# A change to a kernel

A Trainium2 kernel in Tile for eight cores. Each change is traced through the code before it is run; then its result is given, and at the end why.

## The reference

~~~python
import numpy as np
import jax
import jax.numpy as jnp
def _softmax(x, axis=-1):
    return jax.nn.softmax(x, axis=axis)
def _gelu(x):
    return jax.nn.gelu(x, approximate=True)
def _silu(x):
    return jax.nn.silu(x)
def _sigmoid(x):
    return jax.nn.sigmoid(x)
def _layernorm(x, axis=-1, eps=1e-05):
    m = jnp.mean(x, axis=axis, keepdims=True)
    v = jnp.var(x, axis=axis, keepdims=True)
    return (x - m) / jnp.sqrt(v + eps)
def _scatter_add(tgt, idx, src, axis=0):
    return tgt.at[idx].add(src)
def _segment_sum(src, seg, n):
    return jax.ops.segment_sum(src, seg, n)
kernel_name = 'mk_seq_postln_d1_jaxref_r4_46268c'
def setup_float32(seed: int=0):
    np.random.seed(seed)
    _w = jnp.asarray
    def _L0_attn_setup():
        import jax, jax.numpy as jnp
        import numpy as np
        N_HEADS = 16
        def _alibi_causal_mask(T, n_heads, dtype):
            slopes = (1.0 / jnp.power(2.0, jnp.arange(1, n_heads + 1, dtype=dtype)))[:, None, None]
            idx = jnp.arange(T)
            rel = (idx[None, :] - idx[:, None]).astype(dtype)
            alibi = jnp.tril(rel)
            causal = jnp.where(idx[None, :] > idx[:, None], -jnp.inf, 0.0).astype(dtype)
            return (alibi + causal)[None, :, :] * slopes
        key = jax.random.key(0)
        ks = jax.random.split(key, 5)
        B, T, C = (2, 512, 256)
        scale = 0.02
        return {'x': jax.random.normal(ks[0], (B, T, C), dtype=jnp.float32), 'W_attn': jax.random.normal(ks[1], (C, 3 * C), dtype=jnp.float32) * scale, 'b_attn': jax.random.normal(ks[2], (3 * C,), dtype=jnp.float32) * scale, 'W_proj': jax.random.normal(ks[3], (C, C), dtype=jnp.float32) * scale, 'b_proj': jax.random.normal(ks[4], (C,), dtype=jnp.float32) * scale}
    _L0_attn_in = _L0_attn_setup()
    def _L0_ffn_setup():
        import jax, jax.numpy as jnp
        import numpy as np
        D_IN, D_HID = (256, 1024)
        def _ternary(key, shape):
            return jax.random.randint(key, shape, -1, 2).astype(jnp.float32)
        def _tlin(x, w, s):
            return jnp.einsum('bsi,oi->bso', x, w) * s
        key = jax.random.key(0)
        ks = jax.random.split(key, 12)
        inv = lambda fan: 1.0 / np.sqrt(fan).astype(np.float32)
        return {'x': jax.random.normal(ks[0], (4, 512, D_IN), dtype=jnp.float32), 'w1_w': _ternary(ks[1], (D_HID, D_IN)), 'w1_s': jax.random.uniform(ks[2], (D_HID,), dtype=jnp.float32) * inv(D_IN), 'w2_w': _ternary(ks[3], (D_HID, D_IN)), 'w2_s': jax.random.uniform(ks[4], (D_HID,), dtype=jnp.float32) * inv(D_IN), 'h1_w': _ternary(ks[5], (D_HID, D_HID)), 'h1_s': jax.random.uniform(ks[6], (D_HID,), dtype=jnp.float32) * inv(D_HID), 'h2_w': _ternary(ks[7], (D_HID, D_HID)), 'h2_s': jax.random.uniform(ks[8], (D_HID,), dtype=jnp.float32) * inv(D_HID), 'w3_w': _ternary(ks[9], (D_IN, D_HID)), 'w3_s': jax.random.uniform(ks[10], (D_IN,), dtype=jnp.float32) * inv(D_HID)}
    _L0_ffn_in = _L0_ffn_setup()
    _d = {'L0_attn_x': _L0_attn_in['x'], 'L0_attn_W_attn': _L0_attn_in['W_attn'], 'L0_attn_b_attn': _L0_attn_in['b_attn'], 'L0_attn_W_proj': _L0_attn_in['W_proj'], 'L0_attn_b_proj': _L0_attn_in['b_proj'], 'L0_ffn_w1_w': _L0_ffn_in['w1_w'], 'L0_ffn_w1_s': _L0_ffn_in['w1_s'], 'L0_ffn_w2_w': _L0_ffn_in['w2_w'], 'L0_ffn_w2_s': _L0_ffn_in['w2_s'], 'L0_ffn_h1_w': _L0_ffn_in['h1_w'], 'L0_ffn_h1_s': _L0_ffn_in['h1_s'], 'L0_ffn_h2_w': _L0_ffn_in['h2_w'], 'L0_ffn_h2_s': _L0_ffn_in['h2_s'], 'L0_ffn_w3_w': _L0_ffn_in['w3_w'], 'L0_ffn_w3_s': _L0_ffn_in['w3_s']}
    _x0 = _d['L0_attn_x']
    _d['L0_attn_x'] = jax.random.normal(jax.random.fold_in(jax.random.key(0), 1), (1, 4096, 256), dtype=_x0.dtype)
    del _x0
    return _d
def reference_float32(L0_attn_x, L0_attn_W_attn, L0_attn_b_attn, L0_attn_W_proj, L0_attn_b_proj, L0_ffn_w1_w, L0_ffn_w1_s, L0_ffn_w2_w, L0_ffn_w2_s, L0_ffn_h1_w, L0_ffn_h1_s, L0_ffn_h2_w, L0_ffn_h2_s, L0_ffn_w3_w, L0_ffn_w3_s):
    def _L0_attn_ref(x, W_attn, b_attn, W_proj, b_proj):
        import jax, jax.numpy as jnp
        import numpy as np
        N_HEADS = 16
        def _alibi_causal_mask(T, n_heads, dtype):
            slopes = (1.0 / jnp.power(2.0, jnp.arange(1, n_heads + 1, dtype=dtype)))[:, None, None]
            idx = jnp.arange(T)
            rel = (idx[None, :] - idx[:, None]).astype(dtype)
            alibi = jnp.tril(rel)
            causal = jnp.where(idx[None, :] > idx[:, None], -jnp.inf, 0.0).astype(dtype)
            return (alibi + causal)[None, :, :] * slopes
        B, T, C = x.shape
        H = N_HEADS
        D = C // H
        qkv = x @ W_attn + b_attn
        q, k, v = jnp.split(qkv, 3, axis=-1)
        q = q.reshape(B, T, H, D).transpose(0, 2, 1, 3)
        k = k.reshape(B, T, H, D).transpose(0, 2, 1, 3)
        v = v.reshape(B, T, H, D).transpose(0, 2, 1, 3)
        att = jnp.einsum('bhtd,bhsd->bhts', q, k) / jnp.sqrt(jnp.asarray(D, x.dtype))
        att = att + _alibi_causal_mask(T, H, x.dtype)[None]
        att = jax.nn.softmax(att, axis=-1)
        y = jnp.einsum('bhts,bhsd->bhtd', att, v)
        y = y.transpose(0, 2, 1, 3).reshape(B, T, C)
        return y @ W_proj + b_proj
    def _L0_ffn_ref(x, w1_w, w1_s, w2_w, w2_s, h1_w, h1_s, h2_w, h2_s, w3_w, w3_s):
        import jax, jax.numpy as jnp
        import numpy as np
        D_IN, D_HID = (256, 1024)
        def _ternary(key, shape):
            return jax.random.randint(key, shape, -1, 2).astype(jnp.float32)
        def _tlin(x, w, s):
            return jnp.einsum('bsi,oi->bso', x, w) * s
        h = jax.nn.silu(_tlin(x, w1_w, w1_s)) * _tlin(x, w2_w, w2_s)
        h = jax.nn.gelu(_tlin(h, h1_w, h1_s), approximate=False)
        h = jax.nn.gelu(_tlin(h, h2_w, h2_s), approximate=False)
        return _tlin(h, w3_w, w3_s)
    x = L0_attn_x
    x = _layernorm(x + _L0_attn_ref(x, L0_attn_W_attn, L0_attn_b_attn, L0_attn_W_proj, L0_attn_b_proj), axis=-1)
    x = _layernorm(x + _L0_ffn_ref(x, L0_ffn_w1_w, L0_ffn_w1_s, L0_ffn_w2_w, L0_ffn_w2_s, L0_ffn_h1_w, L0_ffn_h1_s, L0_ffn_h2_w, L0_ffn_h2_s, L0_ffn_w3_w, L0_ffn_w3_s), axis=-1)
    return x
_drawn_inputs = setup_float32
def setup_float32(seed=0):
    import zlib
    import numpy as np
    out = dict(_drawn_inputs(seed))
    spreads = {}
    factors = {'L0_attn_W_attn': 3.072,
     'L0_attn_b_attn': 7.598,
     'L0_attn_W_proj': 2.872,
     'L0_attn_b_proj': 2.899,
     'L0_ffn_w1_w': 8.0,
     'L0_ffn_w1_s': 8.0,
     'L0_ffn_w2_w': 8.0,
     'L0_ffn_w2_s': 8.0,
     'L0_ffn_h1_w': 8.0,
     'L0_ffn_h1_s': 8.0,
     'L0_ffn_h2_w': 8.0,
     'L0_ffn_h2_s': 8.0,
     'L0_ffn_w3_w': 8.0,
     'L0_ffn_w3_s': 8.0}
    for name, (base, spread) in spreads.items():
        noise = np.random.default_rng([zlib.crc32(name.encode()), seed]).standard_normal(out[name].shape)
        drawn = base * np.exp(spread * noise) if base else spread * noise
        out[name] = jnp.asarray(drawn.astype(out[name].dtype))
    for name, factor in factors.items():
        out[name] = (out[name] * factor).astype(out[name].dtype)
    return out
def setup_inputs():
    return {k: jnp.asarray(v).astype(jnp.bfloat16) for k, v in setup_float32(0).items()}
def reference(**inputs):
    out = reference_float32(**{k: v.astype(jnp.float32) for k, v in inputs.items()})
    return jax.tree.map(lambda v: v.astype(jnp.bfloat16), out)
~~~

## The kernel

This version passes the check below. Parts that the changes do not touch are left out, as marked.

~~~python
import contextlib
import ml_dtypes
import numpy as np
import concourse.bass as bass
import concourse.tile as tile
from concourse import mybir
BF = mybir.dt.bfloat16
F32 = mybir.dt.float32
ACT = mybir.ActivationFunctionType
ALU = mybir.AluOpType
T, C, H, D, HID = 4096, 256, 16, 16, 1024
NR = 8
# ... lines 13 to 15 left out
def _consts():
# ... lines 17 to 23 left out
    augq = np.zeros((128, 4, 512))
    kc = np.zeros((128, 8, 4))
    qc = np.zeros((NR, 128, 4))
    for g in range(4):
        for s in range(4):
# ... lines 29 to 34 left out
            augq[b : b + 2, g] = 1
            augq[b + 2, g] = -slope * ((i0 >> 4) << 4)
            augq[b + 3, g] = -slope * (i0 & 15)
# ... lines 38 to 48 left out
    bf = dict(ident=np.eye(128), mask=mask, augk=augk, augq=augq, sel=sel)
# ... lines 50 to 52 left out
def _head_banks(c, h):
    w = WIN[h]
    items = []
    for kb in range(8 * c + 8):
        a = max(0, 16 * (kb - 8 * c))
        b = 128 if w is None else min(128, 16 * (kb - 8 * c) + 16 + w // 8)
        if b > a:
            items.append((kb, a, b))
    wide = [x for x in items if x[0] < 8 * c]
    diag = {kb - 8 * c: (kb, a, b) for kb, a, b in items if kb >= 8 * c}
    order = (0, 1, 7, 2, 6, 3, 5, 4) if w is None else range(8)
    banks, cur, n = [], [], 0
    for kb, a, b in wide + [diag[t] for t in order]:
        if n + b - a > 512:
            banks.append((h, cur, n))
            cur, n = [], 0
        cur.append((kb, a, b, n))
        n += b - a
    banks.append((h, cur, n))
    return [(h, segs, n, [o for kb, a, b, o in segs if kb >= 8 * c]) for h, segs, n in banks]
def _runs(offs):
    offs = sorted(offs)
    runs = []
    while offs:
        best = [offs[0]]
        for o in offs[1:]:
            st = o - offs[0]
            r = [offs[0]]
            while r[-1] + st in offs:
                r.append(r[-1] + st)
            if len(r) > len(best):
                best = r
# ... lines 85 to 91 stand in the diff
        for s in range(4):
# ... lines 93 to 99 stand in the diff
        if o + st * ct <= 512:
            v = p[:, bi : bi + nb, o : o + st * ct]
            return v.rearrange("p b (k s) -> p b k s", s=st)[:, :, :, 0:16]
        lo = 512 - st * ct
        v = p[:, bi : bi + nb, lo:512]
        return v.rearrange("p b (k s) -> p b k s", s=st)[:, :, :, o - lo : o - lo + 16]
    x = ins["L0_attn_x"]
    out = outs[0]
    cst = {k: nc.inline_tensor(v, name="cst_" + k) for k, v in _consts().items()}
    with tc.tile_pool(name="per", bufs=1) as per:
        main = contextlib.ExitStack()
# ... lines 111 to 117 stand in the diff
        bcol = per.tile([128, 12], BF, name="bcol")
        bprow = per.tile([1, 256], BF, name="bprow")
        cprow = per.tile([1, 256], BF, name="cprow")
        wa = per.tile([128, 2, 768], BF, name="wa")
# ... lines 122 to 126 left out
        KT = per.tile([128, 4, T], BF, name="KT")
        QT = per.tile([128, 4, 512], BF, name="QT")
        V = per.tile([128, 32, 16, 18], BF, name="V")
        yT = per.tile([128, 4, 512], BF, name="yT")
        z32 = per.tile([128, 4, 256], F32, name="z32")
        zT = per.tile([128, 2, 512], BF, name="zT")
        w1T = per.tile([128, 2, HID], BF, name="w1T")
# ... lines 134 to 139 stand in the diff
        s3b = per.tile([128, 256], BF, name="s3b")
        res_e = per.tile([128, 770], BF, name="res_e")
        res_l = per.tile([128, 256], BF, name="res_l")
        sel = per.tile([128, 4, 128], BF, name="sel")
# ... lines 144 to 152 left out
        def open_pools(stack, p_bufs):
            return [
                stack.enter_context(p)
                for p in (
# ... lines 157 to 164 stand in the diff
        rot, small, ppool, sps, bgps, accps = open_pools(main, 6)
        xTs = {}
        def load_xT(sc):
            xTs[sc] = rot.tile([128, 2, 512], BF, name="xT", tag="xT", bufs=4)
            nc.sync.dma_start_transpose(out=xTs[sc][:], in_=xs[512 * sc : 512 * sc + 512, :])
# ... lines 170 to 173 left out
        def warm(k):
            ps = bgps.tile([128, 512], F32, name="bgw", tag="bg")
            for _ in range(k):
# ... lines 177 to 189 left out
        nc.sync.dma_start_transpose(out=xownT[:], in_=xownr[bass.ds(pid, 1)].rearrange("o q c -> (o q) c"))
# ... lines 191 to 193 left out
        nc.scalar.dma_start(out=augq[:, 0:1], in_=cst["augq"][:, 0:1, :])
        nc.sync.dma_start(out=qct[:], in_=cst["qc"][bass.ds(pid, 1)].rearrange("o p c -> (o p) c"))
        nc.sync.dma_start(out=mask[:], in_=cst["mask"][bass.ds(pid, 1)].rearrange("o p c -> (o p) c"))
        nc.scalar.dma_start(out=wa[:, :, 512:768], in_=wsrc[:, :, 512:768])
        nc.scalar.dma_start(out=augk[:, 1:4], in_=cst["augk"][:, 1:4, :])
        nc.scalar.dma_start(out=augq[:, 1:4], in_=cst["augq"][:, 1:4, :])
# ... lines 200 to 204 left out
        nc.sync.dma_start(out=xown[:], in_=xr[bass.ds(pid, 1)].rearrange("o u b c -> (o u) b c"))
# ... lines 206 to 214 left out
        nc.gpsimd.memset(V[:, 0:8, :, 16:17], 1.0)
        nc.gpsimd.memset(wp[:], 0.0)
        nc.gpsimd.memset(V[:, 8:32, :, 16:17], 1.0)
# ... lines 218 to 221 left out
        for q, nm in enumerate(("w1", "w2", "h1", "h2")):
# ... lines 223 to 226 left out
        for sc in range(4, 8):
            load_xT(sc)
        for nm, dst in (("w1", w1T), ("w2", w2T), ("h1", h1T), ("h2", h2T), ("w3", w3T)):
# ... lines 230 to 232 left out
            for q in range(0, rows, st):
                nc.sync.dma_start_transpose(out=dst[:, :, q : q + st], in_=wsrc[q : q + st, :])
        wkv = wk[:].rearrange("p k h d -> p k (h d)")
        wqv = wq[:].rearrange("p k h d -> p k (h d)")
        def k_evac(sc, g, ps):
            nc.vector.scalar_tensor_tensor(
                out=KT[:, g, 512 * sc : 512 * sc + 512], in0=ps, scalar=kc[:, sc, g : g + 1],
                in1=augk[:, g, :], op0=ALU.add, op1=ALU.add,
            )
        def u_K2(ch, g):
            def f():
                ps = sps.tile([128, 2, 512], F32, name="sc", tag="sc")
                for q in range(2):
                    for k in range(2):
                        nc.tensor.matmul(
                            ps[:, q, :], lhsT=wkv[:, k, 128 * g : 128 * g + 128], rhs=xTs[2 * ch + q][:, k, :],
                            start=(k == 0), stop=(k == 1),
                        )
                for q in range(2):
                    k_evac(2 * ch + q, g, ps[:, q, :])
            return 0.86, f, None
        def u_K(sc, g):
            def f():
                ps = bgps.tile([128, 512], F32, name="bg", tag="bg")
                for k in range(2):
                    nc.tensor.matmul(
                        ps[:], lhsT=wkv[:, k, 128 * g : 128 * g + 128], rhs=xTs[sc][:, k, :], start=(k == 0), stop=(k == 1)
                    )
                k_evac(sc, g, ps[:])
            return 0.45, f, None
        def u_V(sc):
            def f():
                ps = sps.tile([128, 4, 256], F32, name="scv", tag="sc")
                for b in range(4):
                    for k in range(2):
                        nc.tensor.matmul(
                            ps[:, b, :], lhsT=xTs[sc][:, k, 128 * b : 128 * b + 128], rhs=wa[:, k, 512:768],
                            start=(k == 0), stop=(k == 1),
# ... lines 271 to 277 stand in the diff
                    for k in range(2):
                        nc.tensor.matmul(
                            ps[:, b, :], lhsT=xTs[sc][:, k, 256 * hf + 128 * b : 256 * hf + 128 * b + 128],
# ... lines 281 to 287 stand in the diff
                ps = bgps.tile([128, 512], F32, name="bg", tag="bg")
                for k in range(2):
                    nc.tensor.matmul(
                        ps[:], lhsT=wqv[:, k, 128 * g : 128 * g + 128], rhs=xownT[:, k, :], start=(k == 0), stop=(k == 1)
                    )
                nc.vector.scalar_tensor_tensor(
                    out=QT[:, g, :], in0=ps[:], scalar=qc[:, g : g + 1], in1=augq[:, g, :], op0=ALU.add, op1=ALU.add
                )
            return 0.45, f, None
        def u_norm(col, src, n):
            box = []
            def f():
                sq = rot.tile([128, 4, 512], BF, name="sq", tag="sq", bufs=1)
                for gp in range(2):
                    v = src[:, 2 * gp : 2 * gp + 2, :]
                    nc.vector.tensor_tensor(out=sq[:, 2 * gp : 2 * gp + 2, :], in0=v, in1=v, op=ALU.mult)
                box.append(sq)
            def f2():
                ps = bgps.tile([128, 512], F32, name="bg", tag="bg")
                for g in range(4):
                    nc.tensor.matmul(ps[:], lhsT=sel[:, g, :], rhs=box[0][:, g, :], start=(g == 0), stop=(g == 3))
                nc.vector.tensor_reduce(out=nmx[:, col : col + 1], in_=ps[:], axis=mybir.AxisListType.X, op=ALU.max)
            return [(0.21, f, None), (1.05, f2, None)]
# ... lines 311 to 316 left out
        def u_consts():
            ps = bgps.tile([128, 256], F32, name="psk", tag="bg")
# ... lines 319 to 338 left out
        def u_proj(c):
            def f():
                ps = bgps.tile([128, 256], F32, name="psk", tag="bg")
                for g in range(4):
                    nc.tensor.matmul(
                        ps[:], lhsT=yT[:, g, 128 * c : 128 * c + 128], rhs=wp[:, g, :], start=(g == 0), stop=(g == 3)
                    )
                r = rot.tile([128, 256], F32, name="r1", tag="r1")
                nc.vector.tensor_tensor(out=r[:], in0=ps[:], in1=xown[:, c, :], op=ALU.add)
                mv, rstd = layernorm_stats(r[:])
                nc.vector.tensor_scalar(
                    out=z32[:, c, :], in0=r[:], scalar1=mv[:, 0:1], scalar2=rstd[:, 0:1], op0=ALU.subtract, op1=ALU.mult
                )
                zb = rot.tile([128, 256], BF, name="zb", tag="zb")
                nc.vector.tensor_copy(zb[:], z32[:, c, :])
                zbs[c] = zb
            return 0.45, f, None
        zbs = {}
        def u_zT(c):
            def f():
                ps = bgps.tile([128, 2, 128], BF, name="psx", tag="bg")
                for k in range(2):
                    nc.tensor.transpose(ps[:, k, :], zbs[c][:, 128 * k : 128 * k + 128], ident[:])
                nc.vector.tensor_copy(zT[:, :, 128 * c : 128 * c + 128], ps[:])
            return 0.2, f, None
        def ffn_units(t0, n, tailmode):
            hb = rot.tile([128, 8, 256], BF, name="hb", tag="fb", bufs=3)
            g1 = rot.tile([128, 8, 256], BF, name="g1", tag="fb", bufs=3)
            g2 = rot.tile([128, 8, 256], BF, name="g2", tag="fb", bufs=3)
            pre = rot.tile([128, 8, 256], F32, name="pre", tag="wn_h", bufs=1)
            per_bank = 512 // n
            gates = [[10**6] for _ in range(4)]
            units = []
            def do(dt, f):
                if tailmode:
                    f()
                else:
                    later.append((step[0] + dt, f))
            def fps():
                return sps.tile([128, 512], F32, name="psk", tag="sc")
            def group(w, src, kn, o0, evac, gate):
                box = []
                us = []
                allm = [(o, k) for o in range(per_bank) for k in range(kn)]
                for i in range(0, len(allm), 8):
                    def f(i=i):
                        if i == 0:
                            box.append(bgps.tile([128, per_bank, n], F32, name="psk", tag="bg"))
# ... lines 387 to 393 left out
                    us.append((len(allm[i : i + 8]) * n / 1950.0, f, gate if i == 0 else None) + ((1,) if i else ()))
                return us
# ... lines 396 to 399 left out
            def ua1(o0):
                def evac(ps):
                    th = rot.tile([128, 512], F32, name="th", tag="th")
# ... lines 403 to 405 left out
                    def fin():
                        nc.vector.scalar_tensor_tensor(out=pr, in0=tv, scalar=1.0, in1=pr, op0=ALU.add, op1=ALU.mult)
                        nc.gpsimd.tensor_tensor(out=pr, in0=pr, in1=bc(wsf[:, 0, :], o0), op=ALU.mult)
                        if o0 + per_bank == 8:
                            gates[0][0] = step[0] + 1
                    do(1, lambda: nc.scalar.activation(tv, pr, ACT.Tanh))
                    do(2, fin)
                return group(w1T, lambda k: zT[:, k, t0 : t0 + n], 2, o0, evac, None)
            def ua2(o0):
                def evac(ps):
                    nc.vector.tensor_tensor(out=sl(hb, o0), in0=ps, in1=sl(pre, o0), op=ALU.mult)
                    if o0 + per_bank == 8:
                        gates[1][0] = step[0] + 1
                return group(w2T, lambda k: zT[:, k, t0 : t0 + n], 2, o0, evac, gates[0])
            def ub(li, w, src, dst, o0):
                def evac(ps):
                    nc.vector.tensor_tensor(out=sl(pre, o0), in0=ps, in1=bc(wsf[:, li, :], o0), op=ALU.mult)
                    if o0 + per_bank == 8:
                        do(1, lambda: gelu(li, dst))
                return group(w, lambda k: src[:, k, :n], 8, o0, evac, gates[li])
            def gelu(li, dst):
                nc.scalar.activation(dst[:, :, :n], pre[:, :, :n], ACT.Gelu)
                gates[li + 1][0] = step[0] + 2
            def ua_tail(o):
                def f():
                    ps = sps.tile([128, 2, 512], F32, name="sc", tag="sc")
                    for q, w in ((0, w1T), (1, w2T)):
                        for k in range(2):
                            nc.tensor.matmul(
                                ps[:, q, 0:n], lhsT=w[:, k, 128 * o : 128 * o + 128], rhs=zT[:, k, t0 : t0 + n],
                                start=(k == 0), stop=(k == 1),
                            )
                    th = rot.tile([128, 512], F32, name="th", tag="th")
# ... lines 439 to 448 left out
            def ub_tail(li, w, src, dst, o):
                def f():
                    ps = fps()
                    for k in range(8):
                        nc.tensor.matmul(
                            ps[:, 0:n], lhsT=w[:, k, 128 * o : 128 * o + 128], rhs=src[:, k, :n], start=(k == 0), stop=(k == 7)
                        )
                    nc.scalar.activation(dst[:, o, :n], ps[:, 0:n], ACT.Gelu, scale=wsf[:, li, o : o + 1])
                return 0.45, f, None
            def uc(c):
                def f():
                    ps = bgps.tile([128, 256], F32, name="psk", tag="bg")
                    lo = 128 * c - t0
                    for k in range(8):
                        nc.tensor.matmul(ps[:], lhsT=g2[:, k, lo : lo + 128], rhs=w3T[:, k, :], start=(k == 0), stop=(k == 7))
                    r = rot.tile([128, 256], F32, name="r1", tag="r1")
# ... lines 465 to 473 left out
            if tailmode:
                units += [ua_tail(o) for o in range(8)]
                units += [ub_tail(1, h1T, hb, g1, o) for o in range(8)]
                units += [ub_tail(2, h2T, g1, g2, o) for o in range(8)]
            else:
# ... lines 479 to 482 left out
                for li, w, src, dst in ((1, h1T, hb, g1), (2, h2T, g1, g2)):
                    for o in range(0, 8, per_bank):
                        units += ub(li, w, src, dst, o)
            units += [uc(c) for c in range(t0 // 128, (t0 + n) // 128)]
            return units
        def kv_units(ch):
            us = []
            for sc in (2 * ch, 2 * ch + 1):
# ... lines 491 to 509 stand in the diff
            for k in range(max(map(len, mms))):
                for m in mms:
                    if k < len(m):
                        s, c, g, ps, bi, (kb, a, b, off) = m[k]
                        nc.tensor.matmul(
                            ps[:, bi, off : off + b - a], lhsT=KT[s : s + 32, g, 128 * kb : 128 * kb + 128],
                            rhs=QT[s : s + 32, g, 128 * c + a : 128 * c + b], start=True, stop=True,
                            tile_position=(s, 0), skip_group_check=True,
                        )
# ... lines 519 to 527 stand in the diff
                nc.scalar.activation(p[:, :, 0:n0], ps[:, :, 0:n0], ACT.Exp)
            elif n0 == 512 and n1:
                pf, sf = p[:].rearrange("p b n -> p (b n)"), ps[:].rearrange("p b n -> p (b n)")
                nc.scalar.activation(pf[:, 0 : n0 + n1], sf[:, 0 : n0 + n1], ACT.Exp)
            else:
                nc.scalar.activation(p[:, 0, 0:n0], ps[:, 0, 0:n0], ACT.Exp)
                if n1:
                    nc.scalar.activation(p[:, 1, 0:n1], ps[:, 1, 0:n1], ACT.Exp)
            same = len(banks) > 1 and banks[0][3] == banks[1][3]
            for bi in (0,) if same else range(len(banks)):
                nb = 2 if same else 1
                for o, st, ct in _runs(banks[bi][3]):
                    m = mask[:].unsqueeze(1).unsqueeze(1).to_broadcast([128, nb, ct, 16])
                    pv_ = p[:, bi : bi + nb, o : o + 16] if ct == 1 else None
                    if ct == 1:
                        pv_ = p[:, bi : bi + nb, o : o + 16].unsqueeze(2)
                    else:
# ... lines 545 to 580 stand in the diff
            den = rot.tile([128, 128], F32, name="den", tag="den")
            nc.vector.stream_shuffle(den[:], ysb[:], [16] * 32)
            rec = rot.tile([128, 128], F32, name="rec", tag="rec")
# ... lines 584 to 594 stand in the diff
        bg = []
        kvq = []
# ... lines 597 to 636 stand in the diff
                    e[1]()
            def finish_group():
                while bg and len(bg[0]) > 3:
                    bg.pop(0)[1]()
            def pop_bg(budget):
                if bg and len(bg[0]) > 3:
                    cst_, f = bg.pop(0)[:2]
                    f()
                    return budget - cst_
                while urgent and urgent[0][0] <= step[0]:
                    budget -= urgent[0][1]
                    urgent.pop(0)[2]()
                    return budget
                q = kvq if kvq else bg
                if q and budget > 0.2 and (q[0][2] is None or q[0][2][0] <= step[0]):
                    cst_, f = q.pop(0)[:2]
                    f()
                    budget -= cst_
                return budget
            def flush():
                while bg or later:
                    run_later()
# ... lines 659 to 704 stand in the diff
            flush()
            early_all = rot.tile([128, 8, 770], BF, name="early_all", tag="e1", bufs=1)
            late_all = rot.tile([128, 8, 256], BF, name="late_all", tag="e2", bufs=1)
            ov = out.rearrange("o (b u r) c -> u (o b) r c", b=4, u=128, r=8)
            with tc.collective(replica_groups=[list(range(8))], shared_outs=[early_all[:], late_all[:]], sems=2) as cc:
                cc.remote_dma_broadcast_einops(
                    early_all[:], res_e[:], remote_sem=cc.sems[0], repeat="R p f -> S p R f"
                )
                for u in ffn_units(384, 128, True):
                    u[1]()
                cc.remote_dma_broadcast_einops(
                    late_all[:], res_l[:], remote_sem=cc.sems[1], repeat="R p f -> S p R f"
                )
                cc.wait_inc(cc.sems[0], 16, acquire=[early_all[:]])
                cc.wait_inc(cc.sems[1], 16, acquire=[late_all[:]])
            for b in range(3):
                nc.sync.dma_start(out=ov[:, b], in_=early_all[:, :, 256 * b : 256 * b + 256])
            nc.sync.dma_start(out=ov[:, 3], in_=late_all[:])
            cnt = bgps.tile([128, 8], F32, name="cnt", tag="bg")
            nc.tensor.matmul(cnt[0:1, :], lhsT=onec[:], rhs=early_all[:, :, 768], start=True, stop=True)
# ... lines 725 to 727 left out
        main.close()
        def guarded():
            nonlocal rot, small, ppool, sps, bgps, accps
            with contextlib.ExitStack() as stack:
                rot, small, ppool, sps, bgps, accps = open_pools(stack, 1)
                S = ppool.tile([128, 4096], F32, name="S")
                M = ppool.tile([128, 4096], BF, name="M")
                P = ppool.tile([128, 4096], BF, name="P")
                qp = ppool.tile([128, 1], F32, name="qp")
                qcg = ppool.tile([128, 4], F32, name="qcg")
                bv = ppool.tile([128, 256], BF, name="bv")
                bpb = ppool.tile([128, 256], BF, name="bpb")
                wpn = ppool.tile([128, 2, 256], BF, name="wpn")
                Y = ppool.tile([128, 256], F32, name="Y")
                nc.sync.dma_start(out=qp[:], in_=cst["rowidx"][:, :])
# ... lines 743 to 753 left out
                def transposed(dst, src):
                    ps = bgps.tile([128, 2, 128], BF, name="psx", tag="bg")
                    for k in range(2):
                        nc.tensor.transpose(ps[:, k, :], src[:, 128 * k : 128 * k + 128], ident[:])
                    nc.vector.tensor_copy(dst, ps[:])
                orows = out.rearrange("o t c -> (o t) c")
                with tc.For_i(0, 32, 1) as qb:
                    rows = bass.ds(qb * 128, 128)
                    xq = rot.tile([128, 256], BF, name="xq", tag="xq")
                    nc.sync.dma_start(out=xq[:], in_=xs[rows, :])
                    xqT = rot.tile([128, 2, 128], BF, name="xqT", tag="xqT")
                    transposed(xqT[:], xq)
                    ps = sps.tile([128, 4, 128], F32, name="sq4", tag="sc")
# ... lines 767 to 772 left out
                    qT = rot.tile([128, 4, 128], BF, name="qT", tag="qT")
# ... lines 774 to 776 left out
                    nc.sync.dma_start(out=S[:], in_=cst["keyidx"][:, :].to_broadcast([128, 4096]))
                    nc.vector.tensor_scalar(
                        out=M[:], in0=S[:], scalar1=qp[:, 0:1], scalar2=-1e30, op0=ALU.is_gt, op1=ALU.mult
                    )
                    nc.vector.tensor_scalar(out=qp[:], in0=qp[:], scalar1=128.0, scalar2=None, op0=ALU.add)
                    for h in range(16):
                        g, b = h // 4, 32 * (h % 4)
                        for j in range(4):
                            ps = sps.tile([128, 2, 512], F32, name="sc", tag="sc")
                            for q in range(2):
                                nc.tensor.matmul(
                                    ps[:, q, :], lhsT=qT[b : b + 32, g, :],
                                    rhs=KT[b : b + 32, g, 1024 * j + 512 * q : 1024 * j + 512 * q + 512],
                                    start=True, stop=True, tile_position=(b, 0),
                                )
                            cols = slice(1024 * j, 1024 * j + 1024)
                            nc.vector.tensor_tensor(
                                out=S[:, cols], in0=ps[:].rearrange("p b n -> p (b n)"), in1=M[:, cols], op=ALU.add
                            )
                        mx = small.tile([128, 1], F32, name="mx")
                        nc.vector.tensor_reduce(out=mx[:], in_=S[:], axis=mybir.AxisListType.X, op=ALU.max)
                        nc.vector.tensor_scalar(out=mx[:], in0=mx[:], scalar1=-1.0, scalar2=None, op0=ALU.mult)
                        nc.scalar.activation(P[:], S[:], ACT.Exp, bias=mx[:, 0:1])
                        ya = accps.tile([128, 32], F32, name="ya", tag="ya")
                        for k8 in range(4):
                            tp = sps.tile([128, 8, 128], BF, name="tp", tag="sc")
                            pT = rot.tile([128, 8, 128], BF, name="pT", tag="pT")
                            for k in range(8):
                                kb = 8 * k8 + k
                                nc.tensor.transpose(tp[:, k, :], P[:, 128 * kb : 128 * kb + 128], ident[:])
                            nc.vector.tensor_copy(pT[:], tp[:])
                            for k in range(8):
                                kb = 8 * k8 + k
                                nc.tensor.matmul(
                                    ya[:, 0:17], lhsT=pT[:, k, :], rhs=V[:, kb, h, 0:17], start=(kb == 0), stop=(kb == 31)
# ... lines 812 to 817 left out
                    yb = rot.tile([128, 256], BF, name="yb", tag="yb")
                    nc.vector.tensor_tensor(out=yb[:], in0=Y[:], in1=bv[:], op=ALU.add)
                    ybT = rot.tile([128, 2, 128], BF, name="ybT", tag="xqT")
                    transposed(ybT[:], yb)
                    ps = bgps.tile([128, 256], F32, name="psk", tag="bg")
                    for k in range(2):
                        nc.tensor.matmul(ps[:], lhsT=ybT[:, k, :], rhs=wpn[:, k, :], start=(k == 0), stop=(k == 1))
                    r = rot.tile([128, 256], F32, name="r1", tag="r1")
# ... lines 826 to 832 left out
                    zb = rot.tile([128, 256], BF, name="zb", tag="zb")
                    nc.vector.tensor_copy(zb[:], z32[:, 0, :])
                    transposed(zT[:, :, 0:128], zb)
                    for u in ffn_units(0, 128, True):
# ... lines 837 to 841 left out
~~~

## The check

Each version is built for the chip and then run in the instruction-level simulator with its race detector on. The run must end, and the outputs must be finite and agree with the reference within bounds. A version can fail by a data race, a semaphore race, a deadlock, NaN or inf, wrong values, a read of memory that it has not written, or a refusal by the build. The simulator fills memory that was never written with NaN and refuses most reads of bytes that still belong to an earlier tile. Tile gives a tile its slot at its first write; tiles of one tag take their slots in the order in which the code first writes them, while other ready work may be reordered; a deadlock over slots is found when the kernel is built.

## Change 1, to the kernel above

~~~diff
--- before.py
+++ after.py
@@ -85,7 +85,7 @@
         runs.append((best[0], best[1] - best[0] if len(best) > 1 else 16, len(best)))
         offs = [o for o in offs if o not in best]
     return runs
-def _tiles(c, g):
+def _steps(c, g):
     per = [_head_banks(c, 4 * g + s) for s in range(4)]
     order = []
     for k in range(max(map(len, per))):
@@ -93,7 +93,11 @@
             if k < len(per[s]):
                 order.append(per[s][k])
     order.sort(key=lambda b: -b[2])
-    return [order[i : i + 2] for i in range(0, len(order), 2)]
+    steps = []
+    while order:
+        steps.append([t for t in (order[0:2], order[2:4], order[4:5]) if t])
+        order = order[5:]
+    return steps
 def kernel(tc: tile.TileContext, ins: dict, outs: list) -> None:
     nc = tc.nc
     def bass_strided(p, bi, nb, o, st, ct):
@@ -111,7 +115,6 @@
         ident = per.tile([128, 128], BF, name="ident")
         mask = per.tile([128, 16], BF, name="mask")
         augk = per.tile([128, 4, 512], BF, name="augk")
-        augq = per.tile([128, 4, 512], BF, name="augq")
         qct = per.tile([128, 4], F32, name="qct")
         kc = per.tile([128, 8, 4], F32, name="kc")
         qc = per.tile([128, 4], F32, name="qc")
@@ -134,6 +137,7 @@
         w2T = per.tile([128, 2, HID], BF, name="w2T")
         h1T = per.tile([128, 8, HID], BF, name="h1T")
         h2T = per.tile([128, 8, HID], BF, name="h2T")
+        augq = h2T[:, 0:4, 0:512]
         w3T = per.tile([128, 8, C], BF, name="w3T")
         ws = per.tile([128, 4, 8], BF, name="ws")
         wsf = per.tile([128, 3, 8], F32, name="wsf")
@@ -157,8 +161,8 @@
                     tc.tile_pool(name="rot", bufs=2),
                     tc.tile_pool(name="small", bufs=4),
                     tc.tile_pool(name="pp", bufs=p_bufs),
-                    tc.tile_pool(name="sps", bufs=3, space=bass.MemoryType.PSUM),
-                    tc.tile_pool(name="bgps", bufs=1, space=bass.MemoryType.PSUM),
+                    tc.tile_pool(name="sps", bufs=2, space=bass.MemoryType.PSUM),
+                    tc.tile_pool(name="bgps", bufs=2, space=bass.MemoryType.PSUM),
                     tc.tile_pool(name="accps", bufs=1, space=bass.MemoryType.PSUM),
                 )
             ]
@@ -271,7 +275,7 @@
                         )
                 nc.scalar.copy(out=V[:, 4 * sc : 4 * sc + 4, :, 0:16], in_=ps[:].rearrange("p b (h d) -> p b h d", d=16))
             return 0.86, f, None
-        def u_V1(sc, hf):
+        def u_V1(sc, hf, on_act=False):
             def f():
                 ps = bgps.tile([128, 2, 256], F32, name="bgv", tag="bg")
                 for b in range(2):
@@ -281,7 +285,11 @@
                             rhs=wa[:, k, 512:768], start=(k == 0), stop=(k == 1),
                         )
                 kb = 4 * sc + 2 * hf
-                nc.vector.tensor_copy(V[:, kb : kb + 2, :, 0:16], ps[:].rearrange("p b (h d) -> p b h d", d=16))
+                dst, sv = V[:, kb : kb + 2, :, 0:16], ps[:].rearrange("p b (h d) -> p b h d", d=16)
+                if on_act:
+                    nc.scalar.copy(out=dst, in_=sv)
+                else:
+                    nc.vector.tensor_copy(dst, sv)
             return 0.45, f, None
         def u_Q(g):
             def f():
@@ -491,19 +499,24 @@
                 us += [u_V1(sc, 0), u_V1(sc, 1)] + [u_K(sc, g) for g in range(4)]
             return us
         seq = []
+        steps = []
         for c in range(4):
             for g in range(4):
-                ts = _tiles(c, g)
-                for i, t in enumerate(ts):
-                    seq.append((c, g, t, i == 0, i == len(ts) - 1))
+                ss = _steps(c, g)
+                for i, ts in enumerate(ss):
+                    steps.append((c, g, list(range(len(seq), len(seq) + len(ts))), i == len(ss) - 1))
+                    seq += [(c, g, t) for t in ts]
         pt = {}
         spend = {}
         accs = {}
         def qk(*idx):
             mms = []
             for i in idx:
-                c, g, banks, _, _ = seq[i]
-                ps = sps.tile([128, 2, 512], F32, name="sc", tag="sc")
+                c, g, banks = seq[i]
+                if len(banks) == 2:
+                    ps = sps.tile([128, 2, 512], F32, name="sc", tag="sc")
+                else:
+                    ps = sps.tile([128, 1, 512], F32, name="s1", tag="s1", bufs=1)
                 spend[i] = ps
                 for bi, (h, segs, n, _) in enumerate(banks):
                     mms.append([(32 * (h % 4), c, g, ps, bi, seg) for seg in segs])
@@ -519,9 +532,12 @@
             for i in idx:
                 ex(i)
         def ex(i):
-            c, g, banks, _, _ = seq[i]
+            c, g, banks = seq[i]
             ps = spend.pop(i)
-            p = ppool.tile([128, 2, 512], BF, name="p", tag="p")
+            if len(banks) == 2:
+                p = ppool.tile([128, 2, 512], BF, name="p", tag="p")
+            else:
+                p = ppool.tile([128, 1, 512], BF, name="p1", tag="p1", bufs=3)
             n0 = banks[0][2]
             n1 = banks[1][2] if len(banks) > 1 else 0
             if n0 == n1:
@@ -545,36 +561,27 @@
                         pv_ = bass_strided(p, bi, nb, o, st, ct)
                     nc.gpsimd.tensor_tensor(out=pv_, in0=pv_, in1=m, op=ALU.mult)
             pt[i] = p
-        def pv(idx, fill):
-            groups = []
+        def pv(k, fill):
+            c, g, idx, last = steps[k]
+            mms = []
             for i in idx:
-                c, g, banks, first, last = seq[i]
                 p = pt.pop(i)
-                strips = {b[0] % 4 for b in banks}
-                mms = [[(h, c, g, p, bi, seg) for seg in segs] for bi, (h, segs, n, _) in enumerate(banks)]
-                if groups and (groups[-1][0] == g or not (groups[-1][1] & strips)):
-                    groups[-1][2].extend(mms)
-                else:
-                    groups.append([g, strips, mms])
-            order = []
-            for _, _, mms in groups:
-                order += [m[k] for k in range(max(map(len, mms))) for m in mms if k < len(m)]
-            for h, c, g, p, bi, (kb, a, b, off) in order:
+                mms += [[(h, p, bi, seg) for seg in segs] for bi, (h, segs, n, _) in enumerate(seq[i][2])]
+            order = [m[j] for j in range(max(map(len, mms))) for m in mms if j < len(m)]
+            for h, p, bi, (kb, a, b, off) in order:
                 s = 32 * (h % 4)
                 nc.tensor.matmul(
                     acc[s : s + 17, a:b], lhsT=V[:, kb, h, 0:17], rhs=p[:, bi, off : off + b - a],
                     start=(c, h) not in started, stop=True, tile_position=(0, s), skip_group_check=True,
                 )
                 started.add((c, h))
-            if not seq[idx[-1]][4]:
+            if last:
+                norm(c, g)
+            else:
                 for _ in range(fill):
                     nc.tensor.matmul(
                         acc[:], lhsT=zt[:, 0:128], rhs=zt[:, 0:128], start=False, stop=True, skip_group_check=True
                     )
-            for i in idx:
-                c, g, banks, first, last = seq[i]
-                if last:
-                    norm(c, g)
         def norm(c, g):
             ysb = rot.tile([128, 128], F32, name="ysb", tag="ysb")
             nc.vector.tensor_copy(ysb[:], acc[:])
@@ -584,11 +591,11 @@
             nc.vector.reciprocal(rec[:], den[:])
             nc.vector.tensor_tensor(out=yT[:, g, 128 * c : 128 * c + 128], in0=ysb[:], in1=rec[:], op=ALU.mult)
             if g == 3:
-                urgent.append([step[0] + 3, 0.45, u_proj(c)[1]])
-                urgent.append([step[0] + 6, 0.2, u_zT(c)[1]])
+                urgent.append([step[0] + 2, 0.45, u_proj(c)[1]])
+                urgent.append([step[0] + 4, 0.2, u_zT(c)[1]])
                 urgent.sort(key=lambda u: u[0])
                 if c in (1, 2):
-                    later.append((step[0] + 7, lambda: bg.extend(ffn_units(*((0, 256) if c == 1 else (256, 128)), False))))
+                    later.append((step[0] + 5, lambda: start_ffn(*((0, 256) if c == 1 else (256, 128)))))
         step = [0]
         urgent = []
         started = set()
@@ -597,40 +604,38 @@
         later = []
         engines = {mybir.EngineType.PE, mybir.EngineType.Activation, mybir.EngineType.DVE, mybir.EngineType.Pool}
         with tc.manual_schedule(engines=engines):
-            n = len(seq)
+            n = len(steps)
+            future = [11.3 + 23.1 + 11.6]
             def start_chunk(c):
-                if c == 0:
-                    for g in range(4):
-                        kvq.append(u_K2(1, g))
-                    kvq.extend([u_V(2), u_V(3)])
-                elif c < 3:
+                if c < 3:
                     kvq.extend(kv_units(c + 1))
                 if c == 1:
                     urgent.append([step[0] + 2, 0.3, u_consts])
+                    for col, src in [(8, QT[:])] + [(sc, KT[:, :, 512 * sc : 512 * sc + 512]) for sc in range(4)]:
+                        bg.extend(u_norm(col, src, 512))
+                    future[0] -= 5 * 1.26
                 if c == 2:
                     later.append((step[0] + 2, u_w3))
-                if c == 1:
-                    bg.extend(u_norm(8, QT[:], 512))
-                    for sc in range(4):
-                        bg.extend(u_norm(sc, KT[:, :, 512 * sc : 512 * sc + 512], 512))
                 if c == 3:
                     for sc in range(4, 8):
                         bg.extend(u_norm(sc, KT[:, :, 512 * sc : 512 * sc + 512], 512))
                     bg.append((0.0, u_verdict, None))
+                    future[0] -= 4 * 1.26
+            def start_ffn(t0, nt):
+                us = ffn_units(t0, nt, False)
+                future[0] -= sum(u[0] for u in us)
+                bg.extend(us)
             warm(10)
-            u_K2(0, 0)[1]()
-            u_Q(0)[1]()
-            qk(0)
-            u_K2(0, 1)[1]()
-            u_V(0)[1]()
-            qk(1)
-            u_V(1)[1]()
-            qk(2)
-            u_Q(1)[1]()
-            early = {2: [u_K2(0, 2), u_Q(2)], 3: [u_K2(0, 3), u_Q(3)]}
+            for u in (u_K(0, 0), u_K(1, 0), u_Q(0)):
+                u[1]()
+            early = {
+                0: [u_V1(0, 0, True), u_V1(0, 1, True), u_K(0, 1), u_K(1, 1), u_Q(1)],
+                1: [u_V1(1, 0, True), u_V1(1, 1), u_K(0, 2), u_K(1, 2), u_Q(2)],
+                3: [u_K(0, 3), u_K(1, 3), u_Q(3)],
+            }
             cur_chunk = 0
             start_chunk(0)
-            LAG = 4
+            LAG = 2
             def run_later():
                 for e in [e for e in later if e[0] <= step[0]]:
                     later.remove(e)
@@ -659,46 +664,36 @@
                     while bg and (bg[0][2] is None or bg[0][2][0] <= step[0]):
                         bg.pop(0)[1]()
                     step[0] += 1
-            def next_qk(q):
-                nonlocal cur_chunk
-                qs = [i for i in (q, q + 1) if 3 <= i < n]
-                for i in qs:
-                    if seq[i][0] != cur_chunk:
+            used = 0.0
+            for k in range(n + LAG):
+                step[0] += 1
+                run_later()
+                if k < n:
+                    c, g, idx, _ = steps[k]
+                    if c != cur_chunk:
                         finish_group()
                         while kvq:
                             kvq.pop(0)[1]()
-                        cur_chunk = seq[i][0]
-                        start_chunk(cur_chunk)
-                    if seq[i][0] == 0 and i + 2 < n:
-                        for u in early.pop(seq[i + 2][1], ()):
-                            u[1]()
-                if qs:
-                    qk(*qs)
-            pvn = 0
-            for j in range(0, n + 2 * LAG, 2):
-                step[0] += 1
-                left = len([i for i in range(j + 2, n) if seq[i][0] == cur_chunk])
-                steps = max(1, (left + 1) // 2)
-                leftall = max(1, (n - j) // 2 + 1)
-                budget = max(sum(u[0] for u in kvq) / steps, min(1.1, sum(u[0] for u in kvq + bg) / leftall * 1.3))
-                if not kvq:
-                    budget = max(budget, 0.6)
-                run_later()
-                next_qk(j + 1)
-                b0 = budget
+                        cur_chunk = c
+                        start_chunk(c)
+                    left = sum(1 for q in range(k, n) if steps[q][0] == c)
+                    budget = max(sum(u[0] for u in kvq) / left, (sum(u[0] for u in kvq + bg) + future[0]) / max(3, n - k - 2))
+                    budget = b0 = max(0.6, min(budget, 2.4))
+                    qk(*idx[:2])
+                    for u in early.pop(k, ()):
+                        u[1]()
+                else:
+                    budget = b0 = 1.0
+                budget = pop_bg(budget)
+                if b0 > 1.5:
+                    budget = pop_bg(budget)
+                if k >= LAG:
+                    pv(k - LAG, max(0, int((0.6 - used) / 0.066 + 0.9)))
+                budget = pop_bg(budget)
+                if k < n and idx[2:]:
+                    qk(*idx[2:])
                 budget = pop_bg(budget)
                 used = b0 - budget
-                idx = []
-                while pvn < n and pvn <= j - LAG + 3 and len(idx) < 3:
-                    idx.append(pvn)
-                    pvn += 1
-                    if seq[pvn - 1][4]:
-                        break
-                if budget > 0.6:
-                    budget = pop_bg(budget)
-                if idx:
-                    pv(idx, 4 if used > 0.3 and bg and budget > 0.2 else max(0, 8 - int(used / 0.06)))
-                budget = pop_bg(budget)
             finish_group()
             for u in urgent:
                 u[2]()
~~~

### Trace

1. The hunks, in order.
 - `_tiles` becomes `_steps`: up to five banks per step, as tiles of 2, 2 and 1 banks.
 - The separate `augq` tile (4 x 512 x 2 = 4096 bytes per partition) goes. `augq = h2T[:, 0:4, 0:512]` replaces it.
 - `sps` bufs go from 3 to 2, and `bgps` bufs from 1 to 2.
 - `u_V1` may evacuate on ScalarE.
 - `seq` loses its flags, and `steps` holds index lists.
 - `qk` and `ex` use tags `s1` (bufs 1) and `p1` (bufs 3) for single-bank tiles.
 - `pv` takes a step number, and `norm` follows its last step.
 - `norm` shortens the `urgent` and `later` delays and calls `start_ffn`.
 - The main loop has LAG 2, `future`, new `early` keys and a new budget.

2. Splitting. With 8 banks, `order[0:2]`, `order[2:4]`, `order[4:5]` give tiles 2, 2, 1, and the other three give 2, 1. With 4 banks they give 2, 2 and an empty list, which `if t` drops. Every bank appears exactly once. A single can stand in `idx[:2]` when a step has 1 or 3 banks. This closes.

3. PSUM. Main phase: `sc` holds [128, 2, 512] F32, two banks, times 2 is 4. `s1` is 1 bank, `bg` 2, the accumulator pool 1. The sum is 8 of 8 banks. In the guarded phase `sc` is 4, `bg` 2, `ya` 1, so 7. This fits. SBUF: `p1` adds 3 x 1024 = 3072 bytes and `augq` gives back 4096, so nothing grows.

4. Slots of `p`. Can step k need a seventh? Before `pv(k - LAG)` runs, steps k-2, k-1 and k hold at most two `p` tiles each, which is 6, equal to `open_pools(main, 6)`. A third tile is written in `qk(*idx[2:])`, after `pv(k-2)`. Singles number at most three at that moment even if one sits in `idx[:2]`. `s1` has one slot, but its only readers are the exponentials issued in the same `qk` call. No slot cycle follows.

5. Single-bank `ex`. `n1 = 0`, so neither equal counts nor `n0 == 512 and n1` holds, and the else branch writes `p[:, 0, 0:n0]`. Mask runs use `bi = 0`, `nb = 1`. The shapes are right.

6. `pv`. Each head writes `acc[s : s + 17, a:b]` in its own quadrant. The first matmul of (c, h) has start, and later ones of that head do not. The Trainium skill's page on PSUM says first_mm clears the bits of the bank over the written quadrants, so later disjoint columns overwrite and repeated ones add. `norm` runs only when `last` is set, after all steps of (c, g). Fill matmuls are issued only in the other branch. This closes.

7. Readiness at the start. `u_K(0,0)`, `u_K(1,0)`, `u_Q(0)` precede step 0. V for key blocks 0 to 7 comes from `early[0]` and `early[1]`, before `pv(0)` at k = 2. `u_Q(3)` comes after step 3, so group 3 must begin at step 4 or later. That depends on WIN, in left-out lines. Heads with `w is None` have widths 128 down to 16, a total of 576, so two banks each at c = 0. Four such heads are 8 banks and two steps. The exact count stays open.

8. `u_V1(..., True)`: ScalarE reads F32 PSUM and writes bf16 SBUF, both legal. In `norm`, `start_ffn` is called through a lambda that runs after its definition. This closes.

9. The alias. Who writes these bytes before `u_Q` reads them? Writes in code order are:
 - `nc.scalar.dma_start(out=augq[:, 0:1], ...)` and `augq[:, 1:4]`, which put the constants into `h2T[:, 0:4, 0:512]`;
 - then the loop over `("h2", h2T)`, with `nc.sync.dma_start_transpose(out=dst[:, :, q : q + st], in_=wsrc[q : q + st, :])` for q over the rows.
 The destination takes all k planes, so planes 0 to 3 and columns 0 to 511 are replaced. The loop stands in the kernel body at the same level as `wkv = ...`, not inside a function called later. Lines 230 to 232 of it are left out, but the transposing statement is printed with its destination.

10. The read. `u_Q(0)[1]()` is called inside `tc.manual_schedule`, far below that loop. Its evacuation reads `in1=augq[:, g, :]`. Both names are one tile, so Tile's tracked order is constants, then weights, then this read, and the wait is on the weight DMA. No race remains: the accesses are ordered, in the wrong sense. All four `u_Q` calls read h2 weights. Could the sync queue's late loading rescue the constants? No, because the read was traced after that write and therefore waits for it.

11. The size of the damage. `h2_w` is ternary times 8, so `augq` now holds 0 or ±8 in all 128 partitions. In the constants, `augq[b : b + 2, g] = 1` and rows b+2, b+3 carry `-slope * i0` terms that hold scores near zero. Now the cancellation is gone, and the 16 content rows of each head receive 0 or ±8 too. K has W_attn spread 0.061 over 256 channels, near 1 per element. The spurious content part alone has a spread near 8 x 0.82 x 4 = 26, if no scale sits on K (that line is left out). Over millions of scores this passes 88. The position rows of KT, with `augk` and `kc`, can add more when multiplied by 8, though their values are in left-out lines.

12. What follows. `ex` applies `ACT.Exp` with no maximum subtracted, so such scores overflow fp32 to inf. The mask step `nc.gpsimd.tensor_tensor(out=pv_, in0=pv_, in1=m, op=ALU.mult)` can then form inf times 0, which is NaN. `pv` sums these into `acc`, and `norm` takes the reciprocal of the denominator and multiplies.

13. Can the guarded path hide this? `u_norm` squares `QT`, and the count may send the run to `guarded`, which finds its own queries and subtracts a row maximum. The threshold and the branch are left out. Even if it is taken, inf and NaN have already been formed in the fast path. If the overflow did not occur, the wrong Q would give wrong values.

14. Weighing. Slots, banks, splitting and accumulation hold. The certain fault is that `u_Q` adds h2 weights where position constants belong, on every schedule. Its first visible effect is forecast as overflow in the unshifted exponential, with NaN after it. Finite wrong outputs are the next likelihood, and a rescue by the guarded path is a small remainder.

Verdict before the run: it produces NaN or inf (chance of passing: 6 in 100).

### Result

The version produced NaN or inf.

~~~text
concourse.bass_interp.WorkerFailure: Worker process crashed during simulation: 1 (exit code 1), 2 (exit code 1), 3 (exit code 1), 4 (exit code 1), 5 (exit code 1), 6 (exit code 1), 7 (exit code 1), 8 (exit code 1)
Worker 1 raised bass_rust.NonfiniteError: dt.float32@sc_251_set:[[1024, 128], [512, 2], [1, 480]]_acted has 33623 nonfinite elements, 27.362467447916668%
(The other workers' errors are in this exception's `raised`, and on stderr.)
~~~

## Trying a fix

Steps 9 to 12 found this fault. Worker 1's `sc_251_set`, pattern 2 x 480 and `_acted`, fits the equal-bank `ACT.Exp` of `ex`: 33623 of 128 x 960 elements is 27.36 percent. The `augq` constants need bytes unwritten until each `u_Q` has read them; `yT` has the same size.

~~~diff
--- before.py
+++ after.py
@@ -138,5 +138,5 @@
         h1T = per.tile([128, 8, HID], BF, name="h1T")
         h2T = per.tile([128, 8, HID], BF, name="h2T")
-        augq = h2T[:, 0:4, 0:512]
+        augq = yT[:, :, :]
         w3T = per.tile([128, 8, C], BF, name="w3T")
         ws = per.tile([128, 4, 8], BF, name="ws")
~~~

No printed line writes `yT` before `norm`. `norm(c, g)` writes plane g only after scores made from `QT` plane g, hence after `u_Q(g)` read `augq` plane g, so the constants survive. Space stays unchanged, while a separate tile would add 4096 bytes beside the 3072 of `p1`. A left-out early write of `yT`, a guarded read of `augq`, or a hidden fault in the new step order remain risks, judged modest. Chance of passing: 83 in 100.

The patched version passed the check.

The pass confirms that `yT` keeps the constants intact until `u_Q` has read them; the patched version was not run on a chip. The patch cures the fault and keeps the whole change, the saved 4096 bytes included. It adds no wait that matters: `norm(c, g)` already depended on `u_Q(g)` through `QT`. The pass does not show whether a separate tile would have fitted. Nor does it show that the guarded path ran, and whether that path reads `augq`, which `norm` has by then overwritten in `yT`, rests on left-out lines.

## Why change 1 failed

The rule comes from the code: Tile orders conflicting tracked accesses to one tile (those that share bytes, at least one of them a write) as they are written, so a later write replaces the constants and no race is reported. Before the change `augq` had its own tile, which no weight load could reach.

On a chip the same ordered overwrite would corrupt the fast path's scores, so this is more than a checker's objection. Whether the guarded path would then replace the output rests on left-out lines (not run).

The trace in hindsight. The forecast was right. Steps 9, 10 and 12 decided it, and they hold.

Step 11's content spread near 26 recounts correctly, but alone it would put well under 1% of scores past 88. The reported 27.36% therefore likely needs the position rows, whose values are left out and which that step mentions only as an addition. Step 7 left open whether group 3 starts after `early[3]`; the patched version keeps that schedule and passes, which settles it for the simulator. Step 13 rested on the unseen threshold and branch, and the failing run stopped at the exponential.

To carry over. When a constant's own tile is replaced by a view of another tile, list every write to the shared bytes in code order and confirm that none falls between a byte's load with the constant and its last read as the constant, and that the load itself replaces no host data still to be read. Writes to other bytes of the host tile do no harm. Tile's ordering then preserves the overwrite instead of reporting a race.
